# Causal rotary attention and a top-two mixture of experts

A Trainium2 kernel in raw Bass, and a series of changes to it. Each change is traced through the code, then its result is given.

The kernel normalises 64 tiles of 128 tokens, runs causal rotary attention over 32 samples, and scatters each token to two expert slots in `sorted_x`. It then runs 80 expert tiles of 256 rows in bodies of four: the tensor engine multiplies, the scalar engine applies Gelu and evicts, and the vector engine forms the low halves of operands that are split into two float16 parts. Results go to `sorted_y`, from which the gpsimd engine gathers rows into a ring of `RING * TOP`, that is 12, slots of `back`. The vector engine adds them, times their gates, into `acc`, and the sync engine stores `acc` four tiles at a time. Counting semaphores order all of this, among them `gathered[k]` per ring slot, `combined` for each of these updates of `acc`, and `h_gelu`, `h_hi`, `h_hi_act` and `h_lo` for the hidden activations.

## The inputs

The reference program's inputs, by name, type and shape:

~~~text
L0_attn_x: float32 [32, 256, 128]
L0_attn_W_qkv: float32 [3, 16, 64, 128]
L0_attn_W_o: float32 [128, 1024]
L0_ffn_router_w: float32 [128, 9]
L0_ffn_router_b: float32 [9]
L0_ffn_w1: float32 [8, 128, 512]
L0_ffn_w2: float32 [8, 512, 128]
~~~

## The kernel

This version passes the check below. Parts that the changes do not touch are left out, as marked.

~~~python
from contextlib import ExitStack
import concourse.bass as bass
from concourse import mybir
F32 = mybir.dt.float32
F16 = mybir.dt.float16
I32 = mybir.dt.int32
ALU = mybir.AluOpType
ACT = mybir.ActivationFunctionType
AX = mybir.AxisListType
P = 128
B, SEQ, D = 32, 256, 128
H, DK = 16, 64
ROPE = DK // 2
E, F = 8, 512
NT = B * SEQ // P
TPS = SEQ // P
GRP = 4
NG = H // GRP
FB = F // P
TOP = 2
PARTS = (44, 20)
ET = 2 * P
MAX_T = max(PARTS) * P // ET
PART_T = [TOP * n * P // ET + E for n in PARTS]
TILES = sum(PART_T)
NS = E * len(PARTS)
SPARE = P
ROWS = SPARE + TILES * ET
BODY = 4
BITS = E.bit_length() - 1
COMBINE_AT = PART_T[0] // BODY
COMBINED = (0, 2, 2, 2)
RING = sum(COMBINED)
LC = 16
NL = NT // LC
LQ = LC // 4
W_SCALE = 64.0
UNSCALE = 1.0 / W_SCALE
EPS = 1e-5
MASKED = 3.0e38
PW = P + 2 * P
PROLOGUE = ([("rest", 0), ("rest", 1)] + [("rope", j) for j in range(4)]
            + [("rest", 2), ("rest", 3)] + [("rope", j) for j in range(4, 8)] + [("v_low", 0), ("v_low", 1)])
BESIDE = [
    [("rest", 0)], [("rest", 1), ("rope", 0)], [("rope", 1)], [("rope", 2), ("rope", 3)],
    [("rest", 2)], [("rest", 3), ("rope", 4)], [], [("rope", 5), ("rope", 6)],
    [("rope", 7)], [("v_high", 0), ("v_high", 1)], [], [("y", 0)],
    [("v_low", 0)], [("y", 1)], [("v_low", 1)], [],
]
SEND_AT = [1, 9, 12, 14]
NEXT = ("rest", "rope", "v_low")
PJ_BANKS = 3
INV_LAG, T_LAG, OUT_LAG, PV_LAG, O_LAG = 2, 3, 4, 5, 6
def units_of(first, last):
    out = []
    for s, units in enumerate(BESIDE):
        for kind, j in units:
            if (first and kind == "y") or (last and kind in NEXT):
                continue
            out.append((s, kind, j))
    return out
FULL = len(units_of(False, False))
OPEN = len(PROLOGUE) + len(units_of(True, False))
assert FULL % PJ_BANKS == 0 and OPEN % PJ_BANKS == 0
def unit_base(b, first):
    return len(PROLOGUE) if first else OPEN + FULL * (b - 1)
def attention_and_experts(nc, x, wqk, wvo, rw, rb, experts, tables, sorted_x, sorted_y, out):
    with ExitStack() as ctx:
        def sb(name, shape, dt):
            return ctx.enter_context(nc.sbuf_tensor(name, shape, dt))
        def sem(name):
            return ctx.enter_context(nc.semaphore(name))
        acc = sb("acc", [P, NT, D], F32)
        xnT_hi = sb("xnT_hi", [P, NT * P], F16)
        xnT_lo = sb("xnT_lo", [P, NT * P], F16)
        wqk_hi = sb("wqk_hi", [P, 24, P], F16)
        wqk_lo = sb("wqk_lo", [P, 24, P], F16)
# ... lines 78 to 100 left out
        def view(at, words, dt=F32, of=arena):
            v = of[:, at:at + words]
            return v if dt == F32 else v.bitcast(dt)
# ... lines 104 to 117 left out
        def by_part(v):
            return v.rearrange("p (e h) -> p e h", h=len(PARTS))
# ... lines 120 to 150 left out
        bank = [ctx.enter_context(nc.psum_tensor(f"bank{i}", [P, 512], F32)) for i in range(8)]
        PJ, SC, TP = bank[0:3], bank[3:5], bank[5:7]
        PV = bank[7][:, 0:SEQ]
        LG = bank[6:8]
        XB, HB, YB = bank[0:2], bank[2:6], bank[6:8]
        x_in = [sem(f"x_in{i}") for i in range(NL)]
        wqk_in, wvo_in, const_in = sem("wqk_in"), sem("wvo_in"), sem("const_in")
        raw_in = [sem(f"raw_in{e}") for e in range(E)]
        raw_hi, split = sem("raw_hi"), sem("split")
        zeroed, made = sem("zeroed"), sem("made")
        dv = sem("dv")
        mean_done, squared, var_done, rstd_done, xn_done = (sem(n) for n in ("mean_done", "squared", "var_done", "rstd_done", "xn_done"))
        xT_ready, xT_hi, xT_done, logits_ready, exp_logits = (sem(n) for n in ("xT_ready", "xT_hi", "xT_done", "logits_ready", "exp_logits"))
        logits_done, mixed = sem("logits_done"), sem("mixed")
        cleared, held_ready, behind_ready, routed = (sem(n) for n in ("cleared", "held_ready", "behind_ready", "routed"))
        send_ready, sent = sem("send_ready"), sem("sent")
        pj_ready = sem("pj_ready")
        rest_hi, rest_lo = sem("rest_hi"), sem("rest_lo")
        turn_done, rope_sum, rope_hi = (sem(n) for n in ("turn_done", "rope_sum", "rope_hi"))
        q_rope_lo, k_rope_lo = sem("q_rope_lo"), sem("k_rope_lo")
        v_ready = sem("v_ready")
        q_stacked = [sem(f"q_stacked{r}") for r in range(GRP)]
        k_stacked = [sem(f"k_stacked{r}") for r in range(GRP)]
        s_ready, s_masked, exp_done, inv_done, p_ready, t_ready, pv_done = (sem(n) for n in (
            "s_ready", "s_masked", "exp_done", "inv_done", "p_ready", "t_ready", "pv_done"))
        t_out = [sem("t_out_dve"), sem("t_out_act")]
        o_hi, o_done = sem("o_hi"), sem("o_done")
        y_done = sem("y_done")
        xs_in = [sem(f"xs_in{i}") for i in range(BODY)]
        xs_ready, xs_high, xs_done = (sem(n) for n in ("xs_ready", "xs_high", "xs_done"))
        h_ready, h_gelu, h_hi, h_hi_act, h_lo, y2_ready, y2_done = (sem(n) for n in (
            "h_ready", "h_gelu", "h_hi", "h_hi_act", "h_lo", "y2_ready", "y2_done"))
        ys_out = [sem(f"ys_out{i}") for i in range(2)]
        gathered = [sem(f"gathered{i}") for i in range(RING * TOP)]
        combined, stored = sem("combined"), sem("stored")
        block = ctx.enter_context(nc.Block())
        MADE = 6
        ZEROED = 3 + E + 1 + 3
        x_tiles = x.rearrange("b (t p) d -> p (b t) d", p=P)
        out_tiles = out.rearrange("b (t p) d -> p (b t) d", p=P)
        def evicted(b, s):
            return (t_out[0], 4 * b + s // 4 + 1) if s % 4 == 0 else (t_out[1], 12 * b + s - s // 4)
        def over_samples(eng, body):
            body(0, 0, True, False)
            with eng.Fori(0, B // 2 - 1) as i:
                body(2 * i + 1, 1, False, False)
                body(2 * i + 2, 0, False, False)
            body(B - 1, 1, False, True)
        def beside(b, first, last, s):
            return [(kind, j, unit_base(b, first) + n, PJ[(n + (len(PROLOGUE) if first else 0)) % PJ_BANKS], n)
                    for n, (at, kind, j) in enumerate(units_of(first, last)) if at == s]
        def parts(which, rest, g, n=1):
            at = slice(g * SEQ, (g + n) * SEQ)
            if which == 0:
                return q_staged[:, rest, 0, at], q_staged[:, rest, 1, at]
            return k_staged[:, 0, rest, at], k_staged[:, 1, rest, at]
        def owner(kind, b):
            return b + 1 if kind in NEXT else b - 1 if kind == "y" else b
        def read_out(kind, j, of):
            return {"rest": (rest_lo, 4 * of + j + 1), "rope": (turn_done, 8 * of + j + 1), "v_low": (v_ready, 4 * of + j + 1),
                    "v_high": (v_ready, 4 * of + j + 3), "y": (y_done, 2 * of + j + 1)}[kind]
        def before(b, first, last, n):
            if n >= PJ_BANKS:
                _, kind, j = units_of(first, last)[n - PJ_BANKS]
                return read_out(kind, j, owner(kind, b))
            if first:
                return read_out(*PROLOGUE[n - PJ_BANKS], 0)
            _, kind, j = units_of(False, False)[n - PJ_BANKS]
            return read_out(kind, j, owner(kind, b - 1))
        @block.sync
        def _(sp):
# ... lines 222 to 228 left out
            for i in range(4):
                n = ROWS // P // 4
                at, k = i * n, n if i < 3 else ROWS // P - 3 * n
                sp.dma_start(pair[:, at:at + k, :], zero_rows.unsqueeze(1).broadcast_to([P, k, D])).then_inc(cleared, 16)
            sp.dma_start(sorted_y[0:SPARE, :], zero_rows).then_inc(cleared, 16)
            def load_expert(e):
                sp.dma_start(raw_e[e], experts[:, e * 2 * F:(e + 1) * 2 * F]).then_inc(raw_in[e], 16)
            def stack_q(n, parity):
                sp.wait_ge(q_rope_lo, 4 * n + 4)
                for r in range(GRP):
                    for half_at in range(2):
                        sp.dma_start(q_stack[parity][64 * half_at:64 * half_at + 64, r, :, :].rearrange("p l n -> p (l n)"),
                                     q_staged[32 * r:32 * r + 32, :, :, :].rearrange("p k l n -> p (k l n)")).then_inc(q_stacked[r], 16)
            def stack_k(n, parity):
                sp.wait_ge(k_rope_lo, 4 * n + 4)
                for r in range(GRP):
                    for half_at in range(2):
                        sp.dma_start(k_stack[parity][64 * half_at:64 * half_at + 64, NG * r:NG * r + NG, :].rearrange("p h t -> p (h t)"),
                                     k_staged[32 * r:32 * r + 32, half_at, :, :]).then_inc(k_stacked[r], 16)
# ... lines 248 to 270 left out
            def load(i, k):
                at = SPARE + i * ET
                sp.dma_start(xs[k], sorted_x[at:at + ET, :].rearrange("(k p) d -> p k d", p=P) if isinstance(i, int) else
                             sorted_x[bass.ds(at, ET), :].rearrange("(k p) d -> p k d", p=P)).then_inc(xs_in[k], 16)
            sp.wait_ge(sent, 16 * TOP * NT)
            for i in range(BODY):
                load(i, i)
            def body(n, last):
                for k in range(BODY):
                    i = BODY * n + k
                    if not last:
                        sp.wait_ge(xs_ready, i + 1)
                        load(i + BODY, k)
                    sp.wait_ge(y2_done, i + 1)
                    at = SPARE + i * ET
                    rows = sorted_y[at:at + ET, :] if isinstance(i, int) else sorted_y[bass.ds(at, ET), :]
                    sp.dma_start(rows.rearrange("(k p) d -> p k d", p=P), ys[k % 2]).then_inc(ys_out[k % 2], 16)
# ... lines 288 to 290 left out
            with sp.Fori(0, NT // 4) as c:
                sp.wait_ge(combined, 4 * TOP * c + 4 * TOP)
                sp.dma_start(out_tiles[:, bass.ds(c * 4, 4), :], acc[:, bass.ds(c * 4, 4), :]).then_inc(stored, 16)
            sp.wait_ge(stored, 16 * NT // 4)
        @block.gpsimd
        def _(pool):
            pool.dma_start(rw_f[:], rw).then_inc(const_in, 16)
            pool.dma_start(rb_all[:], rb.rearrange("(a e) -> a e", a=1).broadcast_to([P, E + 1])).then_inc(const_in, 16)
            pool.dma_start(rot_q, tables[0]).then_inc(const_in, 16)
            pool.dma_start(rot_k, tables[1]).then_inc(const_in, 16)
            nc.gpsimd.memset(ident[:], 0.0).then_inc(zeroed, 1)
            nc.gpsimd.memset(causal[:], 0.0).then_inc(zeroed, 1)
            nc.gpsimd.memset(half[:], -0.5).then_inc(zeroed, 1)
            for e in range(E + 1):
                nc.gpsimd.memset(rank[:, e:e + 1], float(E + 1 - e)).then_inc(zeroed, 1)
            nc.gpsimd.memset(below, 1.0).then_inc(zeroed, 1)
            nc.gpsimd.memset(ones, 1.0).then_inc(zeroed, 1)
            nc.gpsimd.memset(zero_rows, 0.0).then_inc(zeroed, 1)
            pool.wait_ge(zeroed, ZEROED)
            nc.gpsimd.affine_select(out=ident[:], in_=ident[:], compare_op=ALU.not_equal, fill=1.0, base=0,
                                    pattern=[[-1, P]], channel_multiplier=1).then_inc(made, 1)
# ... lines 312 to 314 left out
            nc.gpsimd.affine_select(out=below, in_=below, compare_op=ALU.is_gt, fill=0.0, base=0,
                                    pattern=[[1, P]], channel_multiplier=-1).then_inc(made, 1)
            nc.gpsimd.iota(lane_i[:], pattern=[[0, 1]], base=0, channel_multiplier=1).then_inc(made, 1)
            nc.gpsimd.iota(grid_i[:], pattern=[[1, max(PART_T)]], base=0, channel_multiplier=0).then_inc(made, 1)
            for i in range(NL):
                ts = slice(i * LC, (i + 1) * LC)
                pool.wait_ge(var_done, i + 1)
                nc.gpsimd.tensor_tensor(rstd[:, ts], small[:, 0, ts], half[:, ts], ALU.pow).then_inc(rstd_done, 1)
            def rope_add(j, m):
                if j >= 4:
                    pool.wait_ge(q_rope_lo, 4 * m + j - 3)
                elif not (isinstance(m, int) and m == 0):
                    pool.wait_ge(k_rope_lo, 4 * m + j - 3)
                pool.wait_ge(turn_done, 8 * m + j + 1)
                t = turned[j % 2]
                nc.gpsimd.tensor_tensor(roped[j % 4], t[:, 0:SEQ], t[:, SEQ:2 * SEQ], ALU.add).then_inc(rope_sum, 1)
            def q_rope_low(j, m):
                pool.wait_ge(rope_hi, 8 * m + j + 1)
                hi, lo = parts(0, 0, j)
                nc.gpsimd.tensor_tensor(lo, roped[j], hi, ALU.subtract).then_inc(q_rope_lo, 1)
            for j in range(8):
                rope_add(j, 0)
                if 1 <= j <= NG:
                    q_rope_low(j - 1, 0)
            def scale(G, s):
                pool.wait_ge(inv_done, G + 1)
                p0, p1 = probs[:, s % 4, 0:P], probs[:, s % 4, P:PW]
                nc.gpsimd.tensor_tensor(p0, p0, inv_total[:, s % 4, 0:1].broadcast_to([P, P]), ALU.mult)
                nc.gpsimd.tensor_scalar(p1, p1, inv_total[:, s % 4, 1:2], 1.0, ALU.mult, ALU.mult).then_inc(p_ready, 1)
            def send(i):
                nc.gpsimd.indirect_dma_start(
                    out=sorted_x, out_offset=bass.IndirectOffsetOnAxis(ap=send_at[:, i:i + 1], axis=0),
                    in_=send_x[:, i // TOP, :], in_offset=None).then_inc(sent, 16)
            def sample(b, parity, first, last):
                for s in range(H):
                    if not first and s in SEND_AT:
                        i = SEND_AT.index(s)
                        if i == 0:
                            pool.wait_ge(send_ready, b)
                        else:
                            pool.wait_ge(sent, 16 * (TPS * TOP * (b - 1) + i))
                    if not (first and s < INV_LAG):
                        scale(16 * b + s - INV_LAG, s - INV_LAG)
                    for kind, j, u, psum, n in beside(b, first, last, s - 3):
                        if kind == "rope" and j < NG:
                            q_rope_low(j, b + 1)
                    for kind, j, u, psum, n in beside(b, first, last, s - 1):
                        if kind == "rope":
                            rope_add(j, b + 1)
                    if not first and s in SEND_AT:
                        send(SEND_AT.index(s))
            over_samples(pool, sample)
            for lag in range(INV_LAG, 0, -1):
                scale(16 * B - lag, H - lag)
            pool.wait_ge(send_ready, B)
            for i in range(TPS * TOP):
                if i > 0:
                    pool.wait_ge(sent, 16 * (TPS * TOP * (B - 1) + i))
                send(i)
            for t in range(0, NT, 2):
                if t in (0, PARTS[0]):
                    have = PART_T[0] if t == 0 else TILES
                    for done in ys_out:
                        pool.wait_ge(done, 16 * have // 2)
                for n in range(TOP):
                    for m in range(2):
                        k = (t + m) % RING * TOP + n
                        if t >= RING:
                            pool.wait_ge(combined, (t - RING) * TOP + 2 * n + m + 1)
                        nc.gpsimd.indirect_dma_start(
                            out=back[k], out_offset=None, in_=sorted_y[0:SPARE + have * ET, :],
                            in_offset=bass.IndirectOffsetOnAxis(ap=slots[:, t + m, n:n + 1], axis=0)).then_inc(gathered[k], 16)
        @block.scalar
        def _(act):
            def raw(dst, src):
                nc.scalar.activation(dst, src, ACT.Copy, scale=W_SCALE).then_inc(raw_hi, 1)
            def square(i):
                act.wait_ge(mean_done, i + 1)
                for t in range(LC):
                    at = i * LC + t
                    last = nc.scalar.activation(xn[i % 2][:, t, :], acc[:, at, :], ACT.Square, bias=neg_mean[:, at:at + 1],
                                                accum_out=small[:, 2, at:at + 1])
                last.then_inc(squared, 1)
            def xT_high(i):
                for q in range(LQ):
                    n = i * LQ + q
                    act.wait_ge(xT_ready, n + 1)
                    nc.scalar.activation(xnT_hi[:, n * 512:(n + 1) * 512], bank[n % 4][:], ACT.Copy).then_inc(xT_hi, 1)
            for i in range(NL):
                square(i)
                if i >= 1:
                    xT_high(i - 1)
                if i == 1:
                    act.wait_ge(const_in, 64)
                    raw(rw_hi[:], rw_f[:])
                    act.wait_ge(wqk_in, 16)
                    raw(wqk_hi[:].rearrange("p g n -> p (g n)"), raw_qk)
                if i == 2:
                    act.wait_ge(wvo_in, 16)
                    raw(wvo_hi[:].rearrange("p k n -> p (k n)"), raw_vo)
            xT_high(NL - 1)
            def rest_high(j, u, psum, m, staged_before):
                if staged_before:
                    if j % 2 == 0:
                        for done in (q_stacked if j < 2 else k_stacked):
                            act.wait_ge(done, 32 * m)
                act.wait_ge(pj_ready, u + 1)
                nc.scalar.activation(parts(j // 2, 1, 2 * (j % 2), 2)[0], psum[:], ACT.Copy,
                                     scale=-UNSCALE / 8 if j < 2 else UNSCALE).then_inc(rest_hi, 1)
            def rope_high(j, m):
                act.wait_ge(rope_sum, 8 * m + j + 1)
                nc.scalar.activation(parts(j // NG, 0, j % NG)[0], roped[j % 4], ACT.Copy).then_inc(rope_hi, 1)
            def v_copy(kind, t, u, psum, done):
                if done is not None:
                    act.wait_ge(pv_done, done)
                act.wait_ge(pj_ready, u + 1)
                at = 0 if kind == "v_low" else 512
                nc.scalar.activation(v_sb[:, t, at:at + 512], psum[:], ACT.Copy, scale=UNSCALE).then_inc(v_ready, 1)
            for n, (kind, j) in enumerate(PROLOGUE):
                if kind == "rest":
# ... lines 435 to 437 left out
                else:
                    v_copy(kind, j, n, PJ[n % PJ_BANKS], None)
            act.wait_ge(logits_done, 1)
            nc.scalar.activation(prob, logit, ACT.Exp).then_inc(exp_logits, 1)
            def t_evict(G, s):
                act.wait_ge(t_ready, G + 1)
                if not (isinstance(G, int) and G < 4):
                    act.wait_ge(pv_done, G - 3)
                nc.scalar.activation(probsT[:, s % 4, :], TP[s % 2][:, 0:PW], ACT.Copy).then_inc(t_out[1], 1)
            def o_high(G, s, parity):
                act.wait_ge(pv_done, G + 1)
                nc.scalar.activation(ot_hi[parity][:, s // 2, :], PV, ACT.Copy).then_inc(o_hi, 1)
            def split_high(e):
                act.wait_ge(raw_in[e], 16)
                nc.scalar.activation(w_hi[:, e, :, :].rearrange("p k f -> p (k f)"), raw_e[e],
                                     ACT.Copy, scale=W_SCALE).then_inc(raw_hi, 1)
            def exps(b, s, first):
                G = 16 * b + s
                act.wait_ge(s_masked, G + 1)
                if not (first and s < 4):
                    act.wait_ge(t_ready, G - 3)
                for t, (at, w) in enumerate(((0, P), (P, 2 * P))):
                    last = nc.scalar.activation(probs[:, s % 4, at:at + w], masked[:, s % 2, at:at + w], ACT.Exp,
                                                bias=neg_max[:, s % 2, t:t + 1], scale=-1.0,
                                                accum_out=total[:, s % 4, t:t + 1])
                last.then_inc(exp_done, 1)
# ... lines 464 to 487 left out
            o_high(16 * B - 1, H - 1, last)
            act.wait_ge(y_done, TPS * B)
            for e in range(4, E):
                split_high(e)
            def xs_part(i, k):
                act.wait_ge(xs_ready, i + 1)
                if not (isinstance(i, int) and i < 2):
                    act.wait_ge(h_ready, 2 * i - 2)
                nc.scalar.activation(xs_hi[k % 2], XB[k % 2][:, 0:ET], ACT.Copy).then_inc(xs_high, 1)
            def output(i, k, first):
                act.wait_ge(y2_ready, i + 1)
                if not first:
                    act.wait_ge(ys_out[k % 2], 16 * (i // 2) if isinstance(i, int) else 8 * (i - k % 2))
                nc.scalar.activation(ys[k % 2].rearrange("p k d -> p (k d)"), YB[k % 2][:, 0:ET], ACT.Copy).then_inc(y2_done, 1)
            def body(n, first, last):
                for k in range(BODY):
                    i = BODY * n + k
                    if not (last and k == BODY - 1):
                        xs_part(i + 1, k + 1)
                    for j in range(2):
                        act.wait_ge(h_ready, 2 * i + j + 1)
                        if not (first and k < 2):
                            act.wait_ge(h_lo, 2 * i + j - 3)
                        nc.scalar.activation(hid[k % 2 * 2 + j], HB[k % 2 * 2 + j][:], ACT.Gelu, scale=UNSCALE).then_inc(h_gelu, 1)
                    act.wait_ge(h_gelu, 2 * i + 2)
                    if not (first and k < 2):
                        act.wait_ge(y2_ready, i - 1)
                    nc.scalar.activation(hid_hi[k % 2][:, 2:4, :].rearrange("p f t -> p (f t)"), hid[k % 2 * 2 + 1],
                                         ACT.Copy).then_inc(h_hi_act, 1)
                    if not (first and k == 0):
                        output(i - 1, (k - 1) % BODY, first and k <= 2)
            xs_part(0, 0)
            body(0, True, False)
            with act.Fori(1, TILES // BODY - 1) as n:
                body(n, False, False)
            body(TILES // BODY - 1, False, True)
            output(TILES - 1, BODY - 1, False)
        @block.vector
        def _(dve):
            steps = [0]
            def step(ins):
                steps[0] += 1
                ins.then_inc(dv, 1)
                dve.wait_ge(dv, steps[0])
            def low(dst, src, hi, n):
                dve.wait_ge(raw_hi, n)
                return nc.vector.scalar_tensor_tensor(dst, src, W_SCALE, hi, ALU.mult, ALU.subtract)
            def xT_low(i):
                for q in range(LQ):
                    n = i * LQ + q
                    dve.wait_ge(xT_hi, n + 1)
                    nc.vector.tensor_tensor(xnT_lo[:, n * 512:(n + 1) * 512], bank[n % 4][:],
                                            xnT_hi[:, n * 512:(n + 1) * 512], ALU.subtract).then_inc(xT_done, 1)
            def means(i):
                ts = slice(i * LC, (i + 1) * LC)
                dve.wait_ge(x_in[i], 16)
                step(nc.vector.reduce_sum(small[:, 1, ts], acc[:, ts, :], axis=AX.X))
                nc.vector.tensor_scalar(neg_mean[:, ts], small[:, 1, ts], -1.0 / D, None, ALU.mult).then_inc(mean_done, 1)
            def normalise(i):
                ts = slice(i * LC, (i + 1) * LC)
                dve.wait_ge(squared, i + 1)
                nc.vector.tensor_scalar(small[:, 0, ts], small[:, 2, ts], 1.0 / D, EPS, ALU.mult, ALU.add).then_inc(var_done, 1)
                if i >= 1:
                    xT_low(i - 1)
                dve.wait_ge(rstd_done, i + 1)
                for t in range(LC):
                    at = i * LC + t
                    last = nc.vector.tensor_scalar(xn[i % 2][:, t, :], acc[:, at, :], neg_mean[:, at:at + 1], rstd[:, at:at + 1],
                                                   ALU.add, ALU.mult)
                last.then_inc(xn_done, 1)
# ... lines 558 to 569 left out
            def per_expert(v):
                return v.unsqueeze(2).broadcast_to([P, NT, E + 1])
# ... lines 572 to 602 left out
            def router_slots():
# ... lines 604 to 612 left out
                nc.vector.tensor_copy(by_part(held)[:, :, 0], first)
                nc.vector.tensor_tensor(by_part(held)[:, :, 1], src[:, :, NT - 1], first, ALU.subtract).then_inc(held_ready, 1)
                dve.wait_ge(made, MADE)
                nc.vector.tensor_copy(lane, lane_i[:])
# ... lines 617 to 657 left out
            def router_mix():
                step(nc.vector.tensor_tensor(small[:, 0, :], skip, rstd[:], ALU.mult))
                step(nc.vector.tensor_tensor(small[:, 1, :], small[:, 0, :], neg_mean[:], ALU.mult))
                step(nc.vector.tensor_scalar(small[:, 2, :], small[:, 0, :], 1.0, None, ALU.add))
                nc.vector.tensor_copy(small[:, 3, :], small[:, 2, :]).then_inc(routed, 1)
            def dispatch(b):
                if not (isinstance(b, int) and b == 0):
                    dve.wait_ge(sent, 16 * TPS * TOP * b)
                for t in range(TPS):
                    tile = b * TPS + t
# ... lines 668 to 673 left out
                own = slots[:, b * TPS:(b + 1) * TPS, :] if isinstance(b, int) else slots[:, bass.ds(b * TPS, TPS), :]
                nc.vector.tensor_copy(send_at[:].rearrange("p (t n) -> p t n", n=TOP), own).then_inc(send_ready, 1)
            def mix(b):
                for t in range(TPS):
                    tile = b * TPS + t
                    if isinstance(tile, int):
                        a, c1, c0 = acc[:, tile, :], small[:, 2, tile:tile + 1], small[:, 1, tile:tile + 1]
                    else:
                        a, c1, c0 = (v[:, bass.ds(tile, 1), :].rearrange("p a d -> p (a d)")
                                     for v in (acc, small[:, 2, :].unsqueeze(2), small[:, 1, :].unsqueeze(2)))
                    last = nc.vector.tensor_scalar(a, a, c1, c0, ALU.mult, ALU.add)
                last.then_inc(mixed, 1)
            def turn(j, u, psum, m):
                dve.wait_ge(pj_ready, u + 1)
                if not (isinstance(m, int) and m == 0 and j < 2):
                    dve.wait_ge(rope_sum, 8 * m + j - 1)
                nc.vector.tensor_tensor(turned[j % 2], psum[:], rot_q if j < NG else rot_k,
                                        ALU.mult).then_inc(turn_done, 1)
            def rest_low(j, psum, m):
                dve.wait_ge(rest_hi, 4 * m + j + 1)
                hi, lo = parts(j // 2, 1, 2 * (j % 2), 2)
                nc.vector.scalar_tensor_tensor(lo, psum[:], -UNSCALE / 8 if j < 2 else UNSCALE, hi,
                                               ALU.mult, ALU.subtract).then_inc(rest_lo, 1)
            def k_rope_low(j, m):
                dve.wait_ge(rope_hi, 8 * m + j + 1)
                hi, lo = parts(1, 0, j - NG)
                nc.vector.tensor_tensor(lo, roped[j % 4], hi, ALU.subtract).then_inc(k_rope_lo, 1)
            for n, (kind, j) in enumerate(PROLOGUE):
                if kind == "rest":
# ... lines 703 to 715 left out
            def mask(b, s, first):
                G = 16 * b + s
                dve.wait_ge(s_ready, G + 1)
                if not (first and s < INV_LAG):
                    invert(G - INV_LAG, s - INV_LAG)
                for t, (at, w) in enumerate(((0, P), (P, 2 * P))):
                    last = nc.vector.tensor_tensor_reduce(
                        out=masked[:, s % 2, at:at + w], in0=SC[s % 2][:, at:at + w], in1=causal[:, at:at + w],
                        scale=1.0, scalar=MASKED, op0=ALU.add, op1=ALU.min, accum_out=neg_max[:, s % 2, t:t + 1])
                last.then_inc(s_masked, 1)
            def invert(G, s):
                dve.wait_ge(exp_done, G + 1)
                nc.vector.reciprocal(inv_total[:, s % 4, :], total[:, s % 4, :]).then_inc(inv_done, 1)
            def t_evict(G, s):
                dve.wait_ge(t_ready, G + 1)
                if not (isinstance(G, int) and G < 4):
                    dve.wait_ge(pv_done, G - 3)
                nc.vector.tensor_copy(probsT[:, s % 4, :], TP[s % 2][:, 0:PW]).then_inc(t_out[0], 1)
            def o_low(J, s, parity):
                dve.wait_ge(o_hi, J + 1)
                j = s // 2
                nc.vector.tensor_tensor(ot_lo[parity][:, j, :], PV, ot_hi[parity][:, j, :], ALU.subtract).then_inc(o_done, 1)
            def y_add(b, t, u, psum):
                dve.wait_ge(mixed, b + 1)
                dve.wait_ge(pj_ready, u + 1)
                tile = b * TPS + t
                a = acc[:, tile, :] if isinstance(tile, int) else acc[:, bass.ds(tile, 1), :].rearrange("p a d -> p (a d)")
                nc.vector.scalar_tensor_tensor(a, psum[:, 0:D], UNSCALE, a, ALU.mult, ALU.add).then_inc(y_done, 1)
            def split_low(e):
                low(w_lo[:, e, :, :].rearrange("p k f -> p (k f)"), raw_e[e],
                    w_hi[:, e, :, :].rearrange("p k f -> p (k f)"), 4 + e).then_inc(split, 1)
            def sample(b, parity, first, last):
                for s in range(H):
                    G = 16 * b + s
# ... lines 750 to 776 left out
            dispatch(B - 1)
            mix(B - 1)
            o_low(8 * B - 1, H - 1, parity)
            for t in range(TPS):
                n = len(units_of(False, True)) + t
                y_add(B - 1, t, unit_base(B - 1, False) + n, PJ[n % PJ_BANKS])
            dve.wait_ge(y_done, TPS * B)
            for e in range(4, E):
                split_low(e)
            def xs_part(i, k):
                dve.wait_ge(xs_high, i + 1)
                if not (isinstance(i, int) and i < 2):
                    dve.wait_ge(h_ready, 2 * i - 2)
                nc.vector.tensor_tensor(xs_lo[k % 2], XB[k % 2][:, 0:ET], xs_hi[k % 2], ALU.subtract).then_inc(xs_done, 1)
            def hidden_parts(i, k, first):
                for j in range(2):
                    dve.wait_ge(h_gelu, 2 * i + j + 1)
                    if j == 0 and not (first and k < 2):
                        dve.wait_ge(y2_ready, i - 1)
                    h = hid[k % 2 * 2 + j]
                    hi, lo = (v[k % 2][:, 2 * j:2 * j + 2, :].rearrange("p f t -> p (f t)") for v in (hid_hi, hid_lo))
                    if j == 0:
                        nc.vector.tensor_copy(hi, h).then_inc(h_hi, 1)
                        dve.wait_ge(h_hi, i + 1)
                    else:
                        dve.wait_ge(h_hi_act, i + 1)
                    nc.vector.tensor_tensor(lo, h, hi, ALU.subtract).then_inc(h_lo, 1)
            def combine(turn, c, n):
                for m in range(2):
                    t = RING * turn + c + m
                    if isinstance(t, int):
                        a, gate = acc[:, t, :], gates[:, t, n:n + 1]
                    else:
                        a = acc[:, bass.ds(t, 1), :].rearrange("p a d -> p (a d)")
                        gate = gates[:, bass.ds(t, 1), n:n + 1].rearrange("p a d -> p (a d)")
                    at = (c + m) * TOP + n
                    dve.wait_ge(gathered[at], 16 * turn + 16)
                    if n > 0:
                        dve.wait_ge(combined, TOP * (t - m) + m + 1)
                    nc.vector.scalar_tensor_tensor(a, back[at], gate, a, ALU.mult, ALU.add).then_inc(combined, 1)
            def body(n, first, last, turn=None):
                for k in range(BODY):
                    i = BODY * n + k
                    if not (last and k == BODY - 1):
                        xs_part(i + 1, k + 1)
                    hidden_parts(i, k, first)
                    if turn is not None:
                        for c in range(sum(COMBINED[:k]), sum(COMBINED[:k + 1]), 2):
                            for m in range(TOP):
                                combine(turn, c, m)
            xs_part(0, 0)
            body(0, True, False)
            with dve.Fori(1, COMBINE_AT) as n:
                body(n, False, False)
            with dve.Fori(COMBINE_AT, TILES // BODY - 1) as n:
                body(n, False, False, n - COMBINE_AT)
            turns = TILES // BODY - COMBINE_AT
            body(TILES // BODY - 1, False, True, turns - 1)
            with dve.Fori(turns, NT // RING) as turn:
                for c in range(0, RING, 2):
                    for m in range(TOP):
                        combine(turn, c, m)
            for c in range(0, NT % RING, 2):
                for m in range(TOP):
                    combine(NT // RING, c, m)
        @block.tensor
        def _(pe):
            mm = nc.tensor.matmul
            def split3(dst, a_hi, a_lo, b_hi, b_lo, start=True, stop=True):
                mm(dst, a_hi, b_lo, start=start, stop=False)
                mm(dst, a_lo, b_hi, start=False, stop=False)
                return mm(dst, a_hi, b_hi, start=False, stop=stop)
            pe.wait_ge(made, 3)
            def logits(i):
                pe.wait_ge(xT_done, (i + 1) * LQ)
                pe.wait_ge(split, 1)
                for t in range(i * LC, (i + 1) * LC):
                    at = t % (NT // 2) * (E + 1)
                    ts = slice(t * P, (t + 1) * P)
                    last = split3(LG[t // (NT // 2)][:, at:at + E + 1], xnT_hi[:, ts], xnT_lo[:, ts], rw_hi[:], rw_lo[:])
                return last
            for i in range(NL):
                pe.wait_ge(xn_done, i + 1)
                for q in range(LQ):
                    n = i * LQ + q
                    if n >= 4:
# ... lines 863 to 869 left out
            def unit(kind, j, b, parity, dst, free):
                if free is not None:
                    pe.wait_ge(*free)
                if kind == "y":
# ... lines 874 to 899 left out
            def scores(b, s, parity, first):
                G = 16 * b + s
# ... lines 902 to 913 left out
            def transposes(G, s, free):
                pe.wait_ge(p_ready, G + 1)
                if free is not None:
                    pe.wait_ge(*free)
                for k in range(3):
                    last = nc.tensor.transpose(TP[s % 2][:, k * P:(k + 1) * P], probs[:, s % 4, k * P:(k + 1) * P], ident[:])
                last.then_inc(t_ready, 1)
# ... lines 921 to 932 left out
            def sample(b, parity, first, last):
                for s in range(H):
                    G = 16 * b + s
# ... lines 936 to 955 left out
            def tokens(i, k):
                if not (isinstance(i, int) and i < 2):
                    pe.wait_ge(xs_done, i - 1)
                pe.wait_ge(xs_in[k % BODY], 4 * (i - k % BODY) + 16)
                for j in range(ET // P):
                    last = nc.tensor.transpose(XB[k % 2][:, j * P:(j + 1) * P], xs[k % BODY][:, j, :], ident[:])
                last.then_inc(xs_ready, 1)
            def expert_weights(w, e, which, at):
                return w[:, bass.ds(e, 1), which, at].rearrange("p a n -> p (a n)")
            def hidden(e, k):
                for j in range(2):
                    for f in range(2):
                        fs = slice((2 * j + f) * P, (2 * j + f + 1) * P)
                        last = split3(HB[k % 2 * 2 + j][:, f * ET:(f + 1) * ET], expert_weights(w_hi, e, 0, fs),
                                      expert_weights(w_lo, e, 0, fs), xs_hi[k % 2], xs_lo[k % 2])
                    last.then_inc(h_ready, 1)
            def down(i, e, k, first):
                pe.wait_ge(h_lo, 2 * i + 2)
                if not first:
                    pe.wait_ge(y2_done, i - 1)
                for j in range(ET // P):
                    ts = slice(j * P, (j + 1) * P)
                    for fb in range(FB):
                        ds = slice(fb * D, (fb + 1) * D)
                        last = split3(YB[k % 2][:, ts], hid_hi[k % 2][:, fb, ts], hid_lo[k % 2][:, fb, ts],
                                      expert_weights(w_hi, e, 1, ds), expert_weights(w_lo, e, 1, ds),
                                      start=(fb == 0), stop=(fb == FB - 1))
                last.then_inc(y2_ready, 1)
            def body(n, first, last):
                packed = pe.value_load(body_experts[0:1, n:n + 1] if isinstance(n, int) else body_experts[0:1, bass.ds(n, 1)],
                                       min_val=0, max_val=E ** (BODY + 1) - 1)
                e = [(packed >> (BITS * k)) & (E - 1) for k in range(BODY + 1)]
                for k in range(BODY):
                    i = BODY * n + k
                    pe.wait_ge(xs_done, i + 1)
                    if not (first and k < 2):
                        pe.wait_ge(h_gelu, 2 * i - 2)
                    if not (last and k == BODY - 1):
                        tokens(i + 1, k + 1)
                    hidden(e[k + 1], k)
                    if not (first and k == 0):
                        down(i - 1, e[k], k - 1, first and k <= 2)
                return e[BODY]
# ... lines 999 to 1006 left out
def rotation_tables(np):
    inv = (1.0 / np.power(np.float32(6000.0), np.arange(0, ROPE, 2, dtype=np.float32) / np.float32(ROPE))).astype(np.float32)
    angle = np.outer(np.arange(SEQ, dtype=np.float32), inv).astype(np.float32)
    angle = np.concatenate([angle, angle], axis=1).T.astype(np.float64)
    sign = np.where(np.arange(ROPE) < ROPE // 2, -1.0, 1.0)[:, None]
    one = np.concatenate([np.cos(angle).astype(np.float32), (sign * np.sin(angle)).astype(np.float32)], axis=1)
    one = np.tile(one, (GRP, 1))
    return np.stack([one * np.float32(-UNSCALE / 8), one * np.float32(UNSCALE)]).astype(np.float32)
def kernel(**inputs):
# ... lines 1016 to 1041 left out
    args = [nc.dram_tensor(f"{n}_dram", a.shape, F32, kind="ExternalInput").ap() for n, a in arrays.items()]
    out = nc.dram_tensor("out_dram", (B, SEQ, D), F32, kind="ExternalOutput").ap()
    sorted_x, sorted_y = (nc.dram_tensor(n, (ROWS, D), F32, kind="Internal").ap() for n in ("sorted_x_dram", "sorted_y_dram"))
# ... lines 1045 to 1048 left out
~~~

## The check

Each version is built for the chip and then run in the instruction-level simulator with its race detector on. The run must end, and the outputs must be finite and agree with the reference within bounds. A version can fail by a data race (a PSUM bank conflict among them), a semaphore race, a deadlock, NaN or inf, wrong values, a read of memory that it has not written, or a refusal by the build. The simulator fills memory that was never written with NaN and refuses most reads of bytes that still belong to an earlier tile.

## Change 1, to the kernel above

~~~diff
--- before.py
+++ after.py
@@ -809,10 +809,10 @@
                     else:
                         a = acc[:, bass.ds(t, 1), :].rearrange("p a d -> p (a d)")
                         gate = gates[:, bass.ds(t, 1), n:n + 1].rearrange("p a d -> p (a d)")
-                    at = (c + m) * TOP + n
+                    at = c * TOP + n
                     dve.wait_ge(gathered[at], 16 * turn + 16)
                     if n > 0:
-                        dve.wait_ge(combined, TOP * (t - m) + m + 1)
+                        dve.wait_ge(combined, TOP * t + n)
                     nc.vector.scalar_tensor_tensor(a, back[at], gate, a, ALU.mult, ALU.add).then_inc(combined, 1)
             def body(n, first, last, turn=None):
                 for k in range(BODY):
~~~

The change makes `combine` compute its slot as `at = c * TOP + n` for both values of `m`, and replaces the threshold of its wait on `combined` with `TOP * t + n`. Two things are to be checked: whether `back[at]` and `gathered[at]` name the slot that the gather of tile `t` fills, and whether the new threshold on `combined` covers the `n = 0` update of the same `acc` tile.

In the gather loop, tile `t + m` goes to slot `k = (t + m) % RING * TOP + n`, with `RING` 6 and `TOP` 2: tile 0 fills slots 0 and 1, tile 1 fills slots 2 and 3. In `combine`, `t` still includes `m`, but `at = c * TOP + n` does not. For `turn = 0`, `c = 0`, `n = 0` both passes read `back[0]`, as updates 1 and 2 of `combined`.

For `n = 1` the threshold is `2t + 1`. With `T` the even tile of the pair, `m = 0` needs `2T + 1` and `m = 1` needs `2T + 3`, the count after the three updates before it. Both cover the `n = 0` update and both are reached.

The slot breaks. The gather for `t = 6`, `n = 0`, `m = 0` refills slot 0 once `combined` is 1. Update 2 also reads `back[0]`, and nothing orders that read before the DMA's write: a data race. Odd tiles also add their neighbour's rows, but outputs are compared only after the run, so the race is met first.

Verdict: it fails with a data race.

Result: the version failed with a data race.

~~~text
RaceCondition: Single-core race (core 0)
WRITE(arena) without proper synchronization with prior op READ(arena) which is DVE instruction #4096, but this WRITE is only synchronized with DVE instructions through #4095. The current op is SDMA packets on SWDGE queue 0 (qPoolDynamic) engines 0,1,2,3,4,5,6,7,8,9,10,11,12,13,14,15 (#144 on engine 0).
Prior Instruction I-4116 : DVE TensorScalarPtr out=[dt.float32@acc_set:R[DVE_tmp_4114][[8192, 128], [1, 128]]] in=[dt.float32@arena_set+5120:[[18432, 128], [1, 128]], dt.float32@gates_set:R[DVE_tmp_4121][[128, 128], [1, 1]], dt.float32@acc_set:R[DVE_tmp_4114][[8192, 128], [1, 128]]] op0=AluOpType.mult reverse0=False op1=AluOpType.add reverse1=False apply_transpose=False is_tensor_scalar_addr=False is_scalar_tensor_tensor=True is_tensor_tensor_scan=False negate_second_output=False  update:S[combined]++1
[cut]
~~~

## Change 2, to the kernel above

~~~diff
--- before.py
+++ after.py
@@ -47,7 +47,7 @@
     [("rope", 7)], [("v_high", 0), ("v_high", 1)], [], [("y", 0)],
     [("v_low", 0)], [("y", 1)], [("v_low", 1)], [],
 ]
-SEND_AT = [1, 9, 12, 14]
+SEND_AT = [1, 10, 12, 14]
 NEXT = ("rest", "rope", "v_low")
 PJ_BANKS = 3
 INV_LAG, T_LAG, OUT_LAG, PV_LAG, O_LAG = 2, 3, 4, 5, 6
@@ -178,8 +178,8 @@
         y_done = sem("y_done")
         xs_in = [sem(f"xs_in{i}") for i in range(BODY)]
         xs_ready, xs_high, xs_done = (sem(n) for n in ("xs_ready", "xs_high", "xs_done"))
-        h_ready, h_gelu, h_hi, h_hi_act, h_lo, y2_ready, y2_done = (sem(n) for n in (
-            "h_ready", "h_gelu", "h_hi", "h_hi_act", "h_lo", "y2_ready", "y2_done"))
+        h_ready, h_gelu, h_hi, h_lo, y2_ready, y2_done = (sem(n) for n in (
+            "h_ready", "h_gelu", "h_hi", "h_lo", "y2_ready", "y2_done"))
         ys_out = [sem(f"ys_out{i}") for i in range(2)]
         gathered = [sem(f"gathered{i}") for i in range(RING * TOP)]
         combined, stored = sem("combined"), sem("stored")
@@ -371,19 +371,18 @@
                 if i > 0:
                     pool.wait_ge(sent, 16 * (TPS * TOP * (B - 1) + i))
                 send(i)
-            for t in range(0, NT, 2):
+            for t in range(NT):
                 if t in (0, PARTS[0]):
                     have = PART_T[0] if t == 0 else TILES
                     for done in ys_out:
                         pool.wait_ge(done, 16 * have // 2)
                 for n in range(TOP):
-                    for m in range(2):
-                        k = (t + m) % RING * TOP + n
-                        if t >= RING:
-                            pool.wait_ge(combined, (t - RING) * TOP + 2 * n + m + 1)
-                        nc.gpsimd.indirect_dma_start(
-                            out=back[k], out_offset=None, in_=sorted_y[0:SPARE + have * ET, :],
-                            in_offset=bass.IndirectOffsetOnAxis(ap=slots[:, t + m, n:n + 1], axis=0)).then_inc(gathered[k], 16)
+                    k = t % RING * TOP + n
+                    if t >= RING:
+                        pool.wait_ge(combined, (t - RING) * TOP + n + 1)
+                    nc.gpsimd.indirect_dma_start(
+                        out=back[k], out_offset=None, in_=sorted_y[0:SPARE + have * ET, :],
+                        in_offset=bass.IndirectOffsetOnAxis(ap=slots[:, t, n:n + 1], axis=0)).then_inc(gathered[k], 16)
         @block.scalar
         def _(act):
             def raw(dst, src):
@@ -509,11 +508,6 @@
                         if not (first and k < 2):
                             act.wait_ge(h_lo, 2 * i + j - 3)
                         nc.scalar.activation(hid[k % 2 * 2 + j], HB[k % 2 * 2 + j][:], ACT.Gelu, scale=UNSCALE).then_inc(h_gelu, 1)
-                    act.wait_ge(h_gelu, 2 * i + 2)
-                    if not (first and k < 2):
-                        act.wait_ge(y2_ready, i - 1)
-                    nc.scalar.activation(hid_hi[k % 2][:, 2:4, :].rearrange("p f t -> p (f t)"), hid[k % 2 * 2 + 1],
-                                         ACT.Copy).then_inc(h_hi_act, 1)
                     if not (first and k == 0):
                         output(i - 1, (k - 1) % BODY, first and k <= 2)
             xs_part(0, 0)
@@ -795,24 +789,21 @@
                         dve.wait_ge(y2_ready, i - 1)
                     h = hid[k % 2 * 2 + j]
                     hi, lo = (v[k % 2][:, 2 * j:2 * j + 2, :].rearrange("p f t -> p (f t)") for v in (hid_hi, hid_lo))
-                    if j == 0:
-                        nc.vector.tensor_copy(hi, h).then_inc(h_hi, 1)
-                        dve.wait_ge(h_hi, i + 1)
-                    else:
-                        dve.wait_ge(h_hi_act, i + 1)
+                    nc.vector.tensor_copy(hi, h).then_inc(h_hi, 1)
+                    dve.wait_ge(h_hi, 2 * i + j + 1)
                     nc.vector.tensor_tensor(lo, h, hi, ALU.subtract).then_inc(h_lo, 1)
-            def combine(turn, c, n):
-                for m in range(2):
-                    t = RING * turn + c + m
+            def combine(turn, c):
+                t = RING * turn + c
+                for n in range(TOP):
                     if isinstance(t, int):
                         a, gate = acc[:, t, :], gates[:, t, n:n + 1]
                     else:
                         a = acc[:, bass.ds(t, 1), :].rearrange("p a d -> p (a d)")
                         gate = gates[:, bass.ds(t, 1), n:n + 1].rearrange("p a d -> p (a d)")
-                    at = (c + m) * TOP + n
+                    at = c * TOP + n
                     dve.wait_ge(gathered[at], 16 * turn + 16)
                     if n > 0:
-                        dve.wait_ge(combined, TOP * (t - m) + m + 1)
+                        dve.wait_ge(combined, TOP * t + n)
                     nc.vector.scalar_tensor_tensor(a, back[at], gate, a, ALU.mult, ALU.add).then_inc(combined, 1)
             def body(n, first, last, turn=None):
                 for k in range(BODY):
@@ -821,9 +812,8 @@
                         xs_part(i + 1, k + 1)
                     hidden_parts(i, k, first)
                     if turn is not None:
-                        for c in range(sum(COMBINED[:k]), sum(COMBINED[:k + 1]), 2):
-                            for m in range(TOP):
-                                combine(turn, c, m)
+                        for c in range(sum(COMBINED[:k]), sum(COMBINED[:k + 1])):
+                            combine(turn, c)
             xs_part(0, 0)
             body(0, True, False)
             with dve.Fori(1, COMBINE_AT) as n:
@@ -833,12 +823,10 @@
             turns = TILES // BODY - COMBINE_AT
             body(TILES // BODY - 1, False, True, turns - 1)
             with dve.Fori(turns, NT // RING) as turn:
-                for c in range(0, RING, 2):
-                    for m in range(TOP):
-                        combine(turn, c, m)
-            for c in range(0, NT % RING, 2):
-                for m in range(TOP):
-                    combine(NT // RING, c, m)
+                for c in range(RING):
+                    combine(turn, c)
+            for c in range(NT % RING):
+                combine(NT // RING, c)
         @block.tensor
         def _(pe):
             mm = nc.tensor.matmul
~~~

The change moves the high-half copy of `hid_hi` wholly to the vector engine, gathers and combines single tiles instead of pairs, and shifts one entry of `SEND_AT`. Two things are to be checked: whether the thresholds on `combined` and `gathered` match the order in which `combine` now runs, and whether the `h_hi` wait in `hidden_parts` covers the write of each half of `hid_hi` before its read.

`combine(turn, c)` updates tile `t = 6 * turn + c` for `n = 0`, then `n = 1`, so update `(t, n)` brings `combined` to `2t + n + 1`, and the wait for `2t + 1` is the `n = 0` update of that `acc` tile. The gather fills slot `t % 6 * 2 + n`, which is `at`; from `t = 6` it waits for `2(t - 6) + n + 1`, exactly the read that frees the slot. So `gathered[at]` gains 16 per turn, as `16 * turn + 16` asks. Turns 0 to 9 and `c` 0 to 3 of turn 10 make the gather loop's 64 tiles.

In `hidden_parts` each half `j` is copied with one increment, two per tile, so `h_hi` at `2i + j + 1` means that copy is complete before the subtraction reads it. `y2_ready` at `i - 1` means `down` of tile `i - 2` is done with the buffer; `down` waits for `h_lo` at `2i + 2`, after both copies.

`SEND_AT` keeps four rising entries, each later send waits on `sent` for the one before, and `dispatch` waits for all four before it refills `send_at`.

Verdict: it passes the check.

Result: the version passed the check.

## Change 3, on top of change 2

~~~diff
--- before.py
+++ after.py
@@ -371,7 +371,7 @@
                 if i > 0:
                     pool.wait_ge(sent, 16 * (TPS * TOP * (B - 1) + i))
                 send(i)
-            for t in range(NT):
+            for t in range(0, NT, 2):
                 if t in (0, PARTS[0]):
                     have = PART_T[0] if t == 0 else TILES
                     for done in ys_out:
~~~

The change makes the gather loop over `t` on the gpsimd engine step by two, and leaves its body as it was. Two things are to be checked: whether the loop still reaches `PARTS[0]`, where `have` becomes `TILES`, and whether each `gathered[at]` that `combine` waits on receives its increment for every tile `t`.

`PARTS[0]` is 44, an even number, so `range(0, NT, 2)` contains both 0 and 44, and `have` would become `TILES` there. This place holds.

The body serves only tile `t`, with `k = t % RING * TOP + n`. For even `t`, `t % 6` is 0, 2 or 4, so `.then_inc(gathered[k], 16)` reaches only slots 0, 1, 4, 5, 8 and 9. `combine` still runs for every `c`, and `c = 1` waits for 16 on `gathered[2]`, which stays 0.

In the first combining body (`n = 13`), at `k = 1`, the vector engine finishes `combine(0, 0)`, which makes `combined` 2, and halts in `combine(0, 1)`. The gpsimd engine passes `t = 6`, whose waits are 1 and 2, and halts at `t = 8`, which needs `2 * 2 + 0 + 1`, or 5. The vector engine never reaches `xs_part(55, 3)`, so the tensor engine halts at `i = 55` on `xs_done`, the scalar engine then lacks `xs_ready` for tile 56, and the sync engine lacks `y2_done` for tile 54. All five engines wait.

Verdict: it deadlocks.

Result: the version deadlocked.

~~~text
DeadlockException: Deadlock detected!
simulate(): machine quiescent with 5 timeline(s) still parked — deadlock:
  The program has branches, so an instruction said to be still to come may never run.
  Core 0: DVE is stuck at I-8280 (FusedRegOps, just before kernel.py:807): gathered2 (Sem184) is 0 and must be >= 16. Nothing found on this core adds to it.
  Core 0: PE is stuck at I-8440 (FusedRegOps, just before kernel.py:949): xs_done (Sem173) is 55 and must be >= 56. DVE I-3769 (TensorTensor, kernel.py:784) adds 1 on each pass of its loop, and DVE is stuck in that loop at I-8280; 6 more instructions would add to it.
[cut]
~~~
